# A change to a kernel

A Trainium2 kernel in raw Bass. Each change is traced through the code before it is run; then its result is given, and at the end why.

## The inputs

From the reference program:

~~~python
kernel_name = 'mk_adj_resnorm_d1_adj_r2_dda808'
_drawn_inputs = setup_inputs
def setup_inputs(seed: int=0):
    np.random.seed(seed)
    _w = jnp.asarray
    def _rec_inputs():
        import jax
        import jax.numpy as jnp
        _gk = jax.random.key(seed)
        x = -0.001003 + 1 * jax.random.normal(jax.random.fold_in(_gk, 1), (64, 128, 384), jnp.float32)
        _a = jax.random.bernoulli(jax.random.fold_in(_gk, 2), 0.0625, (64, 128, 128))
        _a = jnp.logical_or(_a, jnp.swapaxes(_a, -1, -2))
        _a = jnp.logical_or(_a, jnp.eye(128, dtype=bool))
        adj = _a.astype(jnp.int32)
        return (x, adj)
    x, adj = _rec_inputs()
    def _L0_gnn_setup():
        import jax, jax.numpy as jnp
        import numpy as np
        B, L, H = (8, 128, 384)
        R = 128
        NUM_REL = 80
        NUM_BASE = NUM_REL // 2
        key = jax.random.key(seed)
        ks = jax.random.split(key, 12)
        s = 0.02
        E = jax.random.normal(ks[3], (NUM_REL, R), jnp.float32) * s
        E = E.at[0].set(0.0)
        return {'hidden_states': jax.random.normal(ks[0], (B, L, H), jnp.float32), 'heads': jax.random.randint(ks[1], (B, L, L), 0, 2), 'rels': jax.random.randint(ks[2], (B, L, L), 0, NUM_BASE), 'E': E, 'Wadj': jax.random.normal(ks[4], (H, H), jnp.float32) * s, 'badj': jnp.zeros((H,), jnp.float32), 'Wrev': jax.random.normal(ks[5], (H, H), jnp.float32) * s, 'brev': jnp.zeros((H,), jnp.float32), 'Wself': jax.random.normal(ks[6], (H, H), jnp.float32) * s, 'bself': jnp.zeros((H,), jnp.float32), 'Wr': jax.random.normal(ks[7], (H, R), jnp.float32) * s, 'br': jnp.zeros((H,), jnp.float32), 'Wrr': jax.random.normal(ks[8], (H, R), jnp.float32) * s, 'brr': jnp.zeros((H,), jnp.float32)}
    _L0_gnn_all = _L0_gnn_setup()
    _L0_gnn_in = {k: v for k, v in _L0_gnn_all.items() if k in ('E', 'Wadj', 'badj', 'Wrev', 'brev', 'Wself', 'bself', 'Wr', 'br', 'Wrr', 'brr')}
    del _L0_gnn_all
    return {'x': x, 'adj': adj, 'L0_gnn_E': _L0_gnn_in['E'], 'L0_gnn_Wadj': _L0_gnn_in['Wadj'], 'L0_gnn_badj': _L0_gnn_in['badj'], 'L0_gnn_Wrev': _L0_gnn_in['Wrev'], 'L0_gnn_brev': _L0_gnn_in['brev'], 'L0_gnn_Wself': _L0_gnn_in['Wself'], 'L0_gnn_bself': _L0_gnn_in['bself'], 'L0_gnn_Wr': _L0_gnn_in['Wr'], 'L0_gnn_br': _L0_gnn_in['br'], 'L0_gnn_Wrr': _L0_gnn_in['Wrr'], 'L0_gnn_brr': _L0_gnn_in['brr']}
def setup_inputs(seed=0):
    import zlib
    import numpy as np
    out = dict(_drawn_inputs(seed))
    spreads = {'L0_gnn_badj': (0.0, 0.1),
     'L0_gnn_brev': (0.0, 0.1),
     'L0_gnn_bself': (0.0, 0.1),
     'L0_gnn_br': (0.0, 0.1),
     'L0_gnn_brr': (0.0, 0.1)}
    factors = {}
    for name, (base, spread) in spreads.items():
        noise = np.random.default_rng([zlib.crc32(name.encode()), seed]).standard_normal(out[name].shape)
        drawn = base * np.exp(spread * noise) if base else spread * noise
        out[name] = jnp.asarray(drawn.astype(out[name].dtype))
    for name, factor in factors.items():
        out[name] = (out[name] * factor).astype(out[name].dtype)
    return out
~~~

## The kernel

This version passes the check below. Parts that the changes do not touch are left out, as marked.

~~~python
from contextlib import ExitStack
import concourse.bass as bass
from concourse import mybir
fp32 = mybir.dt.float32
fp32r = mybir.dt.float32r
i32 = mybir.dt.int32
ALU = mybir.AluOpType
ACT = mybir.ActivationFunctionType
AX = mybir.AxisListType
B, N, H = 64, 128, 384
R = 128
NUM_REL, NUM_BASE = 80, 40
P = 128
HC = H // P
G = 4
NG = B // G
UNROLL = 2 * G
ITERS = B // UNROLL
EPS = 1e-5
# ... lines 20 to 48 stand in the diff
    with ExitStack() as ctx:
        def sb(name, shape, dt=fp32):
            return ctx.enter_context(nc.sbuf_tensor(name, shape, dt))
        def sem(name):
# ... lines 53 to 59 stand in the diff
        w_nb = sb("w_nb", [P, HC, H])
        nb_hi = sb("nb_hi", [P, HC, H], fp32r)
# ... lines 62 to 73 stand in the diff
        adj_in = [sb(f"adj_in{s}", [P, G, N], i32) for s in range(2)]
        a_r = [sb(f"a_r{s}", [P, G, N], fp32r) for s in range(2)]
        t_sum = [sb(f"t_sum{s}", [P, G, H]) for s in range(2)]
        y_out = [sb(f"y_out{s}", [P, G, H]) for s in range(2)]
        factors = [sb(f"factors{s}", [KB, G, N], fp32r) for s in range(2)]
        deg = [sb(f"deg{s}", [P, G]) for s in range(2)]
        inv_deg = [sb(f"inv_deg{s}", [P, G]) for s in range(2)]
# ... lines 81 to 87 left out
        odd_scratch = sb("odd_scratch", [P, G, N])
        x_hi = [sb(f"x_hi{s}", [P, HC * N], fp32r) for s in range(2)]
        x_lo = [sb(f"x_lo{s}", [P, HC * N], fp32r) for s in range(2)]
# ... lines 91 to 94 left out
        odd = sb("odd", [P, 2])
        odd_sum = sb("odd_sum", [P, 1])
        verdict = sb("verdict", [P, 1])
        flag = sb("flag", [1, 1], i32)
# ... lines 99 to 109 left out
        g_z = [sb(f"g_z{s}", [P, H]) for s in range(2)]
        g_t = sb("g_t", [P, H])
        g_stats = sb("g_stats", [P, 6])
        g_mv = sb("g_mv", [P, 5])
# ... lines 114 to 119 stand in the diff
        ps_z = banks[2:4]
        ps_s = banks[4:6]
        ps_c = banks[6:8]
# ... lines 123 to 138 stand in the diff
        xt_done = sem("xt_done")
        x_hi_done = sem("x_hi_done")
        x_lo_done = sem("x_lo_done")
        z_done = sem("z_done")
# ... lines 143 to 145 left out
        ctx_done = sem("ctx_done")
        resid_done = sem("resid_done")
        s_done = sem("s_done")
        t_done = sem("t_done")
        stats_done = sem("stats_done")
        y_done = sem("y_done")
        cast_done = sem("cast_done")
        at_done = sem("at_done")
        odd_done = sem("odd_done")
        odd_summed = sem("odd_summed")
        deg_row_done = sem("deg_row_done")
        factors_done = sem("factors_done")
        deg_done = sem("deg_done")
        deg_max_done = sem("deg_max_done")
        inv_deg_done = sem("inv_deg_done")
        moments_done = sem("moments_done")
        var_eps_done = sem("var_eps_done")
        root_done = sem("root_done")
# ... lines 164 to 173 stand in the diff
        g_act = sem("g_act")
        g_stored = sem("g_stored")
        class At:
            def __init__(self, it, k):
                self.it, self.k = it, k
                self.fixed = isinstance(it, int)
                self.slot, self.j, self.gslot = k % 2, k % G, (k // G) % 2
            def __add__(self, n):
# ... lines 182 to 187 stand in the diff
                return self.it * (UNROLL // G) + (self.k // G + 1 + n)
            def group_exists(self, n=0):
                return not self.fixed or 0 <= self.it * (UNROLL // G) + self.k // G + n < NG
            def transfers(self, n=0):
                return self.it * 16 + 16 * ((self.k // G + n) // 2 + 1)
        def wait(eng, s, count):
            if not isinstance(count, int) or count > 0:
                eng.wait_ge(s, count)
        def run_steps(eng, step, first, last):
            for k in range(first, UNROLL):
                step(At(0, k))
            with eng.Fori(1, ITERS - 1) as it:
                for k in range(UNROLL):
                    step(At(it, k))
            for k in range(last + 1 - UNROLL * (ITERS - 1)):
                step(At(ITERS - 1, k))
        G_COUNTED, G_COPIED, G_VAR, G_DVE = 22, 26, 37, 43
        block = ctx.enter_context(nc.Block())
# ... lines 206 to 214 stand in the diff
                s = at.gslot
                loads, stores = at.group_exists(2), at.group_exists(-1)
                to_load = at.group(1) if at.fixed else sp.snap(at.group(1))
                to_store = at.group(-2) if at.fixed else sp.snap(at.group(-2))
                if loads:
                    wait(sp, cast_done, at.group())
                    wait(sp, deg_done, at.group())
                    sp.dma_start(adj_in[s][:, :, :], dram(adj_groups, to_load)).then_inc(adj_loaded[s], 16)
                    wait(sp, resid_done, at.graphs(G - 1))
                    sp.dma_start(x_in[s][:, :, :], dram(x_groups, to_load)).then_inc(x_loaded[s], 16)
                if stores:
                    wait(sp, y_done, at.graphs(-1))
# ... lines 227 to 265 stand in the diff
                        last = nc.tensor.transpose(ps_xt[:, c * N:(c + 1) * N],
                                                   x_in[nxt.gslot][:, nxt.j, c * P:(c + 1) * P], ident)
                    last.then_inc(xt_done, 1)
                prev = at + -1
                if prev.exists():
                    wait(pe, z_hi_done, prev.graphs())
                    wait(pe, ctx_done, prev.graphs(-2))
                    a = a_r[prev.gslot][:, prev.j, :]
                    nc.tensor.matmul(ps_c[prev.slot][:, 0:H], a, z_hi[prev.slot][:, :], start=True, stop=False)
# ... lines 275 to 323 stand in the diff
                    for c in range(HC):
                        nc.tensor.transpose(banks[0][:, c * N:(c + 1) * N], gx[:, c * P:(c + 1) * P], ident)
                    nc.tensor.transpose(banks[1][:, 0:N], g_a[:, :], ident).then_inc(g_pe, 1)
                    pe.wait_ge(g_dve, b * G_DVE + G_COUNTED)
                    for s in range(2):
                        nc.tensor.transpose(banks[2 + s][0:NUM_REL + 1, 0:N], g_cnt[s][:, :], ident)
                    for s, w in enumerate((w_adj, w_rev)):
# ... lines 331 to 337 stand in the diff
                    nc.tensor.matmul(banks[6][:, 0:H], g_at[:, :], g_z[0][:, :], start=True, stop=True)
                    nc.tensor.matmul(banks[7][:, 0:H], g_a[:, :], g_z[1][:, :], start=True, stop=True)
# ... lines 340 to 366 stand in the diff
                    if done.j == 0:
                        wait(act, rstd_done, done.group())
                        wait(act, shift_done, done.group())
                        wait(act, stored[done.gslot], done.transfers(-2))
                    nc.scalar.activation(y_out[done.gslot][:, done.j, :], t_sum[done.gslot][:, done.j, :],
                                         ACT.Identity, bias=shift[done.gslot][:, done.j:done.j + 1],
                                         scale=rstd[done.gslot][:, done.j:done.j + 1]).then_inc(y_done, 1)
                if at.j == 2 and at.group_exists(-1):
                    s = 1 - at.gslot
                    wait(act, var_eps_done, at.group(-1))
                    nc.scalar.activation(root[s][:, :], var_eps[s][:, :], ACT.Sqrt).then_inc(root_done, 1)
                if at.exists():
                    wait(act, z_done, at.graphs())
                    wait(act, c_done, at.graphs(-2))
                    nc.scalar.copy(z_hi[at.slot][:, :], ps_z[at.slot][:, 0:H]).then_inc(z_hi_done, 1)
                nxt = at + 1
                if nxt.exists():
# ... lines 384 to 389 stand in the diff
                    if prev.j == 0:
                        wait(act, inv_deg_done, prev.group())
                    wait(act, resid_done, prev.graphs(-2))
                    nc.scalar.activation(ctx_sb[prev.slot][:, :], ps_c[prev.slot][:, 0:H], ACT.Copy,
                                         scale=inv_deg[prev.gslot][:, prev.j:prev.j + 1]).then_inc(ctx_done, 1)
            run_steps(act, step, -1, B - 1 + NORM_LAG)
            act.wait_ge(flag_ready, 1)
# ... lines 397 to 401 left out
        def _(pool):
            def step(at):
                cast = at.j == 0 and at.group_exists(1)
                s, nxt, prev = 1 - at.gslot, at + G, at + -1
                if cast:
                    wait(pool, adj_loaded[s], nxt.transfers())
                    wait(pool, c_done, at.graphs(-1))
                    wait(pool, odd_done, at.group(-1))
                if prev.exists():
                    wait(pool, t_done, prev.graphs(-2))
                    wait(pool, ctx_done, prev.graphs())
                    nc.gpsimd.tensor_tensor(resid[prev.slot][:, :], ctx_sb[prev.slot][:, :],
                                            x_in[prev.gslot][:, prev.j, :], ALU.add).then_inc(resid_done, 1)
                if cast:
                    nc.gpsimd.tensor_copy(a_r[s][:, :, :], adj_in[s][:, :, :]).then_inc(cast_done, 1)
            run_steps(pool, step, -4, B)
        def general(dve, b):
# ... lines 419 to 433 left out
            v(g_tmp[:, :], g_at[:, :], float(NUM_BASE), float(NUM_REL - 1), ALU.add, ALU.min)
            v(g_idx[:, 1, :], g_at[:, :], 0.0, None, ALU.is_gt)
            link(nc.vector.tensor_tensor(g_idx[:, 1, :], g_idx[:, 1, :], g_tmp[:, :], ALU.mult))
# ... lines 437 to 443 stand in the diff
                link(nc.vector.tensor_reduce(g_cnt[s][:, NUM_REL:NUM_REL + 1], a[:, :], AX.X, ALU.add))
                d = g_cnt[s][:, NUM_REL:NUM_REL + 1]
                v(g_inv[:, s:s + 1], d, 0.0, None, ALU.is_le)
# ... lines 447 to 476 left out
            v(g_ln[:, 5:6], g_ln[:, 4:5], -0.5, 1.5, ALU.mult, ALU.add)
            link(nc.vector.tensor_tensor(g_ln[:, 6:7], g_ln[:, 5:6], g_ln[:, 2:3], ALU.mult))
            v(g_y[:, :], g_t[:, :], g_mv[:, 0:1], g_ln[:, 6:7], ALU.subtract, ALU.mult)
# ... lines 480 to 505 stand in the diff
                    s = old.gslot
                    wait(dve, resid_done, old.graphs())
                    wait(dve, s_done, old.graphs())
                    wait(dve, y_done, old.graphs(-UNROLL - min(old.k, 0)))
                    nc.vector.tensor_tensor(t_sum[s][:, old.j, :], ps_s[old.slot][:, 0:H], resid[old.slot][:, :],
                                            ALU.add).then_inc(t_done, 1)
                if at.exists():
                    wait(dve, z_hi_done, at.graphs())
                    nc.vector.tensor_tensor(z_lo[at.slot][:, :], ps_z[at.slot][:, 0:H],
                                            z_hi[at.slot][:, :].bitcast(fp32), ALU.subtract).then_inc(z_lo_done, 1)
                nxt = at + 1
                if nxt.exists():
                    wait(dve, x_hi_done, nxt.graphs())
                    wait(dve, s_done, nxt.graphs(-2))
                    nc.vector.tensor_tensor(x_lo[nxt.slot][:, :], ps_xt[:, 0:HC * N],
                                            x_hi[nxt.slot][:, :].bitcast(fp32), ALU.subtract).then_inc(x_lo_done, 1)
                if old.exists():
                    wait(dve, t_done, old.graphs())
                    nc.vector.bn_stats(stats[old.gslot][:, old.j, :],
                                       t_sum[old.gslot][:, old.j, :]).then_inc(stats_done, 1)
                if at.j == 0 and at.group_exists():
                    s = at.gslot
                    wait(dve, at_done, at.group())
                    nc.vector.scalar_tensor_tensor(out=odd_scratch[:, :, :],
                                                   in0=ps_chk[:, :].rearrange("p (j n) -> p j n", j=G), scalar=0.0,
                                                   in1=a_r[s][:, :, :].bitcast(fp32), op0=ALU.is_gt,
# ... lines 532 to 537 stand in the diff
                    s = 1 - at.gslot
                    wait(dve, stats_done, at.graphs(-2))
                    m, st, steps = moments[s], stats[s], 5 * at.group(-1)
                    nc.vector.tensor_tensor(m[:, 0, :], st[:, :, 1], st[:, :, 4], ALU.add).then_inc(moments_done, 1)
                    nc.vector.tensor_tensor(m[:, 1, :], st[:, :, 1], st[:, :, 4], ALU.subtract).then_inc(moments_done, 1)
                    nc.vector.tensor_tensor(m[:, 2, :], st[:, :, 2], st[:, :, 5], ALU.add).then_inc(moments_done, 1)
                    wait(dve, moments_done, steps - 3)
                    nc.vector.tensor_tensor(m[:, 3, :], m[:, 1, :], m[:, 1, :], ALU.mult).then_inc(moments_done, 1)
                    wait(dve, moments_done, steps - 2)
                    nc.vector.tensor_scalar(m[:, 4, :], m[:, 2, :], 1.0 / H, EPS, ALU.mult, ALU.add).then_inc(moments_done, 1)
                    wait(dve, moments_done, steps)
                    nc.vector.scalar_tensor_tensor(out=var_eps[s][:, :], in0=m[:, 3, :], scalar=0.25, in1=m[:, 4, :],
                                                   op0=ALU.mult, op1=ALU.add).then_inc(var_eps_done, 1)
                if at.j == 2 and at.group_exists(-1):
                    s = 1 - at.gslot
                    w, steps = newton[s], 4 * at.group(-1)
                    wait(dve, root_done, at.group(-1))
                    nc.vector.reciprocal(w[:, 0, :], root[s][:, :]).then_inc(newton_done, 1)
                    wait(dve, newton_done, steps - 3)
# ... lines 557 to 560 left out
                    nc.vector.tensor_scalar(w[:, 3, :], w[:, 2, :], -0.5, 1.5, ALU.mult, ALU.add).then_inc(newton_done, 1)
                    wait(dve, newton_done, steps)
                    nc.vector.tensor_tensor(rstd[s][:, :], w[:, 3, :], w[:, 0, :], ALU.mult).then_inc(rstd_done, 1)
# ... lines 564 to 590 stand in the diff
           L0_gnn_Wr, L0_gnn_br, L0_gnn_Wrr, L0_gnn_brr):
    import numpy as np
# ... lines 593 to 605 stand in the diff
               for name, a in arrays.items()}
    out = nc.dram_tensor("out", (B, N, H), fp32, kind="ExternalOutput").ap()
    graph_layer(nc, out=out, **tensors)
    return run_bass_kernel_spmd(nc, [arrays], core_ids=[0]).results[0]["out"]
~~~

## The check

Each version is built for the chip and then run in the instruction-level simulator with its race detector on. The run must end, and the outputs must be finite and agree with the reference within bounds. A version can fail by a data race, a semaphore race, a deadlock, NaN or inf, wrong values, a read of memory that it has not written, or a refusal by the build. The simulator fills memory that was never written with NaN and refuses most reads of bytes that still belong to an earlier tile. The race detector takes semaphore waits and drains, with what follows from them, as order. Queue order serves between TensorE's matmuls and transposes, except in the row-tile case below; on another engine it does not order a compute instruction's write after an earlier compute instruction's read, whatever the distance. It also counts as data races, when nothing orders them, two engines on one PSUM bank and 32-partition quadrant, reads included; two matmuls from different row tiles of one tiling mode into one bank and quadrant; and two Pool instructions in which different Q7 cores both read or both write the same 16 partitions, the cores being counted from each operand's start partition. A wait on an engine's compute instruction covers its earlier compute instructions. Most reads of SBUF or PSUM bytes last written under another tensor's name are refused, padding included.

## Change 1, to the kernel above

~~~diff
--- before.py
+++ after.py
@@ -20,29 +20,25 @@
 NORM_LAG = 7
 KB = 64
 LOW = 32
-C_ID, C_IOTA = 0, P
-C_SEL_R = C_IOTA + NUM_REL
-C_SEL_RR = C_SEL_R + KB
-C_SEL_B = C_SEL_RR + KB
-C_LIM = C_SEL_B + KB
-C_ONE = C_LIM + 2
-C_END = C_ONE + P
+C_ID = 0
+C_SEL = C_ID + P
+C_LIM = C_SEL + KB
+C_END = C_LIM + 2
+R_E, R_WR, R_WRR, R_END = 0, NUM_REL, NUM_REL + H, NUM_REL + 2 * H
+B_ADJ, B_REV, B_SELF, B_R, B_RR = range(5)
 def constants():
     import numpy as np
     t = np.zeros((P, C_END), np.float32)
     t[:, C_ID:C_ID + P] = np.eye(P)
-    t[:, C_IOTA:C_IOTA + NUM_REL] = np.arange(NUM_REL)
-    t[:, C_ONE:C_ONE + P] = 1.0
     for m in (0, LOW):
-        t[[1, NUM_REL], C_SEL_R + m] = 1.0
-        t[[NUM_BASE + 1, NUM_REL], C_SEL_RR + m] = 1.0
-        t[2, C_SEL_B + m + 1] = 1.0
-        t[[0, 1], C_SEL_B + m + 2] = 1.0
+        t[[B_R, B_RR], C_SEL + m] = 1.0
+        t[B_SELF, C_SEL + m + 1] = 1.0
+        t[[B_ADJ, B_REV], C_SEL + m + 2] = 1.0
         t[m, C_LIM:C_LIM + 2] = 0.0, N
         t[m + 1, C_LIM:C_LIM + 2] = 1.0, 1.0
         t[m + 2, C_LIM:C_LIM + 2] = 0.0, 1.0
-    return t
-def graph_layer(nc, x, adj, ET, WadjT, badj, WrevT, brev, WselfT, bself, WrT, br, WrrT, brr, table, out):
+    return t, np.tile(np.arange(NUM_REL, dtype=np.float32), (P, 1))
+def graph_layer(nc, x, adj, WadjT, WrevT, WselfT, rel_weights, bias_rows, table, count_to_80, out):
     x_groups = x.rearrange("(g e) i h -> g i e h", e=G)
     adj_groups = adj.rearrange("(g e) i j -> g i e j", e=G)
     out_groups = out.rearrange("(g e) i h -> g i e h", e=G)
@@ -53,7 +49,9 @@
             return ctx.enter_context(nc.semaphore(name))
         tab = sb("tab", [P, C_END])
         ident = tab[:, C_ID:C_ID + P]
+        ones = sb("ones", [P, P])
         ones_r = sb("ones_r", [P, P], fp32r)
+        ident_r = sb("ident_r", [P, P], fp32r)
         w_adj = sb("w_adj", [P, HC, H])
         w_rev = sb("w_rev", [P, HC, H])
         w_self = sb("w_self", [P, HC, H])
@@ -62,12 +60,9 @@
         nb_lo = sb("nb_lo", [P, HC, H], fp32r)
         self_hi = sb("self_hi", [P, HC, H], fp32r)
         self_lo = sb("self_lo", [P, HC, H], fp32r)
-        e_t = sb("e_t", [R, NUM_REL])
-        wr_t = sb("wr_t", [R, H])
-        wrr_t = sb("wrr_t", [R, H])
-        ew_r = sb("ew_r", [NUM_REL + 1, H])
-        ew_rr = sb("ew_rr", [NUM_REL + 1, H])
-        biases = sb("biases", [3, H])
+        rel = sb("rel", [R, R_END])
+        e_sel = sb("e_sel", [R, 2, KB])
+        biases = sb("biases", [5, H])
         bias_all = sb("bias_all", [KB, H], fp32r)
         bias_rhs = sb("bias_rhs", [KB, H], fp32r)
         x_in = [sb(f"x_in{s}", [P, G, H]) for s in range(2)]
@@ -114,6 +109,9 @@
         g_ln = sb("g_ln", [P, 8])
         g_y = sb("g_y", [P, H])
         g_bias = sb("g_bias", [1, 3, H])
+        g_iota = sb("g_iota", [P, NUM_REL])
+        ew_r = sb("ew_r", [NUM_REL + 1, H])
+        ew_rr = sb("ew_rr", [NUM_REL + 1, H])
         banks = [ctx.enter_context(nc.psum_tensor(f"bank{i}", [P, 512], fp32)) for i in range(8)]
         ps_xt = banks[0]
         ps_chk = banks[1]
@@ -123,16 +121,19 @@
         table_in = sem("table_in")
         nb_w_in = sem("nb_w_in")
         self_w_in = sem("self_w_in")
-        rel_w_in = sem("rel_w_in")
+        rel_in = sem("rel_in")
+        first_x_loaded = sem("first_x_loaded")
         x_loaded = [sem(f"x_loaded{s}") for s in range(2)]
         adj_loaded = [sem(f"adj_loaded{s}") for s in range(2)]
         stored = [sem(f"stored{s}") for s in range(2)]
-        setup_dve = sem("setup_dve")
-        nb_split = sem("nb_split")
-        self_split = sem("self_split")
+        nb_sum_done = sem("nb_sum_done")
+        nb_hi_done = sem("nb_hi_done")
+        nb_lo_done = sem("nb_lo_done")
         self_hi_done = sem("self_hi_done")
-        ones_ready = sem("ones_ready")
-        ew_ready = sem("ew_ready")
+        self_lo_done = sem("self_lo_done")
+        consts_ready = sem("consts_ready")
+        e_sel_zero = sem("e_sel_zero")
+        e_sel_ready = sem("e_sel_ready")
         bias_summed = sem("bias_summed")
         bias_hi_done = sem("bias_hi_done")
         bias_ready = sem("bias_ready")
@@ -164,10 +165,14 @@
         newton_done = sem("newton_done")
         rstd_done = sem("rstd_done")
         shift_done = sem("shift_done")
-        verdict_steps = sem("verdict_steps")
+        odd_cleared = sem("odd_cleared")
         verdict_ready = sem("verdict_ready")
         verdict_summed = sem("verdict_summed")
         flag_ready = sem("flag_ready")
+        g_setup_in = sem("g_setup_in")
+        g_setup_pe = sem("g_setup_pe")
+        g_setup_dve = sem("g_setup_dve")
+        last_stored = sem("last_stored")
         g_loaded = sem("g_loaded")
         g_pe = sem("g_pe")
         g_dve = sem("g_dve")
@@ -182,6 +187,8 @@
                 return At(self.it, self.k + n)
             def exists(self):
                 return not self.fixed or 0 <= UNROLL * self.it + self.k < B
+            def is_graph(self, b):
+                return self.fixed and UNROLL * self.it + self.k == b
             def graphs(self, n=0):
                 return self.it * UNROLL + (self.k + 1 + n)
             def group(self, n=0):
@@ -206,9 +213,13 @@
         @block.sync
         def _(sp):
             sp.dma_start(tab[:, :], table).then_inc(table_in, 16)
-            for g in range(2):
-                sp.dma_start(x_in[g][:, :, :], x_groups[g]).then_inc(x_loaded[g], 16)
-                sp.dma_start(adj_in[g][:, :, :], adj_groups[g]).then_inc(adj_loaded[g], 16)
+            sp.dma_start(x_in[0][:, 0:1, :], x_groups[0][:, 0:1, :]).then_inc(first_x_loaded, 16)
+            sp.dma_start(adj_in[0][:, :, :], adj_groups[0]).then_inc(adj_loaded[0], 16)
+            sp.dma_start(x_in[0][:, 1:G, :], x_groups[0][:, 1:G, :]).then_inc(x_loaded[0], 16)
+            sp.dma_start(rel[:, :], rel_weights).then_inc(rel_in, 16)
+            sp.dma_start(biases[:, :], bias_rows).then_inc(rel_in, 16)
+            sp.dma_start(adj_in[1][:, :, :], adj_groups[1]).then_inc(adj_loaded[1], 16)
+            sp.dma_start(x_in[1][:, :, :], x_groups[1]).then_inc(x_loaded[1], 16)
             def step(at):
                 if at.j:
                     return
@@ -227,39 +238,63 @@
                     sp.dma_start(dram(out_groups, to_store), y_out[1 - s][:, :, :]).then_inc(stored[1 - s], 16)
             def dram(t, i):
                 return t[i] if isinstance(i, int) else t[bass.ds(i, 1)].squeeze(0)
-            run_steps(sp, step, 0, B)
+            run_steps(sp, step, 0, B - 1)
+            for j in range(G):
+                b = B - G + j
+                sp.wait_ge(y_done, b + 1)
+                sp.dma_start(out[b], y_out[(NG - 1) % 2][:, j, :]).then_inc(last_stored, 16)
+            sp.wait_ge(flag_ready, 1)
+            general_needed = sp.value_load(flag[0:1, 0:1], min_val=0, max_val=P) > 0
             for s in range(2):
-                sp.wait_ge(stored[s], 16 * NG // 2)
-            sp.wait_ge(flag_ready, 1)
-            with sp.If(sp.value_load(flag[0:1, 0:1], min_val=0, max_val=P) > 0):
+                sp.wait_ge(stored[s], 16 * len(range(s, NG - 1, 2)))
+            sp.wait_ge(last_stored, 16 * G)
+            with sp.If(general_needed):
+                sp.dma_start(g_iota[:, :], count_to_80).then_inc(g_setup_in, 16)
+                for dst, row in ((ew_r[NUM_REL:NUM_REL + 1, :], B_R), (ew_rr[NUM_REL:NUM_REL + 1, :], B_RR),
+                                 (g_bias[:, 0, :], B_ADJ), (g_bias[:, 1, :], B_REV), (g_bias[:, 2, :], B_SELF)):
+                    sp.dma_start(dst, bias_rows[row:row + 1, :]).then_inc(g_setup_in, 16)
                 with sp.Fori(0, B) as b:
-                    sp.wait_ge(g_stored, b * 16)
                     sp.dma_start(gx[:, :], x[bass.ds(b, 1)].squeeze(0)).then_inc(g_loaded, 16)
                     sp.dma_start(gadj[:, :], adj[bass.ds(b, 1)].squeeze(0)).then_inc(g_loaded, 16)
                     sp.wait_ge(g_dve, (b + 1) * G_DVE)
                     sp.dma_start(out[bass.ds(b, 1)].squeeze(0), g_y[:, :]).then_inc(g_stored, 16)
-                sp.wait_ge(g_stored, B * 16)
+                    sp.wait_ge(g_stored, (b + 1) * 16)
+                    sp.wait_ge(g_setup_in, 16 * 6)
         @block.tensor
         def _(pe):
-            def products(bank, rhs_hi, rhs_lo, x_slot, more=None):
-                terms = [(x_hi, rhs_hi), (x_hi, rhs_lo), (x_lo, rhs_hi)]
+            def products(bank, slot, w_hi, w_lo, before, closed):
+                terms = [(x_hi, w_hi), (x_hi, w_lo), (x_lo, w_hi)]
                 for n, (lhs, rhs) in enumerate(terms):
-                    if lhs is x_lo and more is not None:
-                        more()
                     for c in range(HC):
-                        last = nc.tensor.matmul(bank[:, 0:H], lhs[x_slot][:, c * N:(c + 1) * N], rhs[:, c, :],
-                                                start=(n == 0 and c == 0), stop=(n == len(terms) - 1 and c == HC - 1))
+                        before(n, c)
+                        last = nc.tensor.matmul(bank[:, 0:H], lhs[slot][:, c * N:(c + 1) * N], rhs[:, c, :],
+                                                start=(n == 0 and c == 0),
+                                                stop=(closed and n == len(terms) - 1 and c == HC - 1))
                 return last
+            def degree_rows(of):
+                wait(pe, cast_done, of.group())
+                wait(pe, odd_done, of.group(-1))
+                nc.tensor.matmul(ps_chk[:, :], ones_r[:, :], a_r[of.gslot][:, :, :],
+                                 start=True, stop=True).then_inc(deg_row_done, 1)
             def step(at):
                 g = at.gslot
                 if at.exists():
                     wait(pe, x_hi_done, at.graphs())
                     wait(pe, z_lo_done, at.graphs(-2))
-                    products(ps_z[at.slot], nb_hi, nb_lo, at.slot,
-                             lambda: wait(pe, x_lo_done, at.graphs())).then_inc(z_done, 1)
+                    def before(term, c):
+                        if at.is_graph(0) and term == 0:
+                            wait(pe, nb_hi_done, c + 1)
+                        if at.is_graph(0) and term == 1:
+                            wait(pe, nb_lo_done, c + 1)
+                        if term == 2 and c == 0:
+                            wait(pe, x_lo_done, at.graphs())
+                    products(ps_z[at.slot], at.slot, nb_hi, nb_lo, before, True).then_inc(z_done, 1)
                 nxt = at + 1
                 if nxt.exists():
-                    if nxt.j == 0:
+                    if nxt.is_graph(0):
+                        wait(pe, table_in, 16)
+                        wait(pe, first_x_loaded, 16)
+                    elif nxt.j == 0 or nxt.is_graph(1):
                         wait(pe, x_loaded[nxt.gslot], nxt.transfers())
                     wait(pe, x_lo_done, nxt.graphs(-1))
                     for c in range(HC):
@@ -275,49 +310,50 @@
                     wait(pe, z_lo_done, prev.graphs())
                     nc.tensor.matmul(ps_c[prev.slot][:, 0:H], a, z_lo[prev.slot][:, :],
                                      start=False, stop=True).then_inc(c_done, 1)
-                if at.j == 0 and at.group_exists():
-                    wait(pe, factors_done, at.group())
-                    for j in range(G):
-                        last = nc.tensor.transpose(ps_chk[:, j * N:(j + 1) * N], a_r[g][:, j, :].bitcast(fp32), ident)
-                    last.then_inc(at_done, 1)
-                if at.j == 2 and at.group_exists(1):
-                    wait(pe, cast_done, at.group(1))
-                    wait(pe, odd_done, at.group())
-                    nc.tensor.matmul(ps_chk[:, :], ones_r[:, :], a_r[1 - g][:, :, :],
-                                     start=True, stop=True).then_inc(deg_row_done, 1)
+                if at.j == 2 and at.group_exists(1) and not at.is_graph(-2):
+                    degree_rows(at + G)
                 if at.exists():
                     wait(pe, t_done, at.graphs(-2))
+                    if at.is_graph(1):
+                        wait(pe, bias_ready, 2)
+                    def before(term, c):
+                        if at.is_graph(0) and term == 0:
+                            wait(pe, self_hi_done, c + 1)
+                        if at.is_graph(0) and term == 1:
+                            wait(pe, self_lo_done, c + 1)
+                    bank = ps_s[at.slot]
+                    products(bank, at.slot, self_hi, self_lo, before, False)
+                    if at.is_graph(0):
+                        pe.wait_ge(e_sel_ready, 2)
+                        pe.wait_ge(rel_in, 32)
+                        bias_bank = ps_s[1][0:KB, 0:H]
+                        nc.tensor.matmul(bias_bank, e_sel[:, 0, :], rel[:, R_WR:R_WR + H], start=True, stop=False)
+                        nc.tensor.matmul(bias_bank, e_sel[:, 1, :], rel[:, R_WRR:R_WRR + H], start=False, stop=False)
+                        nc.tensor.matmul(bias_bank, tab[0:5, C_SEL:C_SEL + KB], biases[:, :],
+                                         start=False, stop=True).then_inc(bias_summed, 1)
+                        degree_rows(at)
+                    if at.is_graph(0):
+                        wait(pe, bias_ready, 2)
                     if at.j == 0:
                         wait(pe, factors_done, at.group())
-                    bank = ps_s[at.slot]
-                    nc.tensor.matmul(bank[:, 0:H], factors[g][:, at.j, :], bias_rhs[:, :], start=True, stop=False)
-                    for n, (lhs, rhs) in enumerate([(x_hi, self_hi), (x_hi, self_lo), (x_lo, self_hi)]):
-                        for c in range(HC):
-                            last = nc.tensor.matmul(bank[:, 0:H], lhs[at.slot][:, c * N:(c + 1) * N], rhs[:, c, :],
-                                                    start=False, stop=(n == 2 and c == HC - 1))
-                    last.then_inc(s_done, 1)
-            pe.wait_ge(rel_w_in, 16 * 10)
-            nc.tensor.matmul(ps_z[0][0:NUM_REL, 0:H], e_t[:, :], wr_t[:, :], start=True, stop=True)
-            nc.tensor.matmul(ps_z[1][0:NUM_REL, 0:H], e_t[:, :], wrr_t[:, :],
-                             start=True, stop=True).then_inc(setup_dve, 1)
-            pe.wait_ge(ew_ready, 2)
-            pe.wait_ge(table_in, 16)
-            nc.tensor.matmul(ps_s[0][0:KB, 0:H], tab[0:NUM_REL + 1, C_SEL_R:C_SEL_R + KB], ew_r[:, :],
-                             start=True, stop=False)
-            nc.tensor.matmul(ps_s[0][0:KB, 0:H], tab[0:NUM_REL + 1, C_SEL_RR:C_SEL_RR + KB], ew_rr[:, :],
-                             start=False, stop=False)
-            nc.tensor.matmul(ps_s[0][0:KB, 0:H], tab[0:3, C_SEL_B:C_SEL_B + KB], biases[:, :],
-                             start=False, stop=True).then_inc(bias_summed, 1)
-            pe.wait_ge(ones_ready, 1)
-            pe.wait_ge(bias_ready, 2)
-            pe.wait_ge(nb_split, 2)
-            pe.wait_ge(self_split, 1)
+                    nc.tensor.matmul(bank[:, 0:H], factors[g][:, at.j, :], bias_rhs[:, :],
+                                     start=False, stop=True).then_inc(s_done, 1)
+                if at.j == 0 and at.group_exists():
+                    for j in range(G):
+                        last = nc.tensor.matmul(ps_chk[:, j * N:(j + 1) * N], a_r[g][:, j, :], ident_r[:, :],
+                                                start=True, stop=True)
+                    last.then_inc(at_done, 1)
+            pe.wait_ge(consts_ready, 2)
             run_steps(pe, step, -2, B)
             pe.wait_ge(verdict_ready, 1)
-            nc.tensor.matmul(ps_chk[0:1, 0:1], verdict[:, 0:1], tab[:, C_ONE:C_ONE + 1],
+            nc.tensor.matmul(ps_chk[0:1, 0:1], verdict[:, 0:1], ones[:, 0:1],
                              start=True, stop=True).then_inc(verdict_summed, 1)
             pe.wait_ge(flag_ready, 1)
             with pe.If(pe.value_load(flag[0:1, 0:1], min_val=0, max_val=P) > 0):
+                for s, w in enumerate((R_WR, R_WRR)):
+                    nc.tensor.matmul(banks[2 + s][0:NUM_REL, 0:H], rel[:, R_E:R_E + NUM_REL], rel[:, w:w + H],
+                                     start=True, stop=True).then_inc(g_setup_pe, 1)
+                pe.wait_ge(g_setup_dve, 2)
                 with pe.Fori(0, B) as b:
                     pe.wait_ge(g_loaded, (b + 1) * 32)
                     pe.wait_ge(g_dve, b * G_DVE + 1)
@@ -331,7 +367,7 @@
                         for c in range(HC):
                             nc.tensor.matmul(banks[4 + s][:, 0:H], g_xt[:, c * N:(c + 1) * N], w[:, c, :],
                                              start=(c == 0), stop=False)
-                        last = nc.tensor.matmul(banks[4 + s][:, 0:H], tab[0:1, C_ONE:C_ONE + P], g_bias[:, s, :],
+                        last = nc.tensor.matmul(banks[4 + s][:, 0:H], ones[0:1, :], g_bias[:, s, :],
                                                 start=False, stop=True)
                     last.then_inc(g_pe, 1)
                     pe.wait_ge(g_dve, b * G_DVE + G_COPIED)
@@ -340,27 +376,24 @@
                     for c in range(HC):
                         nc.tensor.matmul(banks[0][:, 0:H], g_xt[:, c * N:(c + 1) * N], w_self[:, c, :],
                                          start=(c == 0), stop=False)
-                    nc.tensor.matmul(banks[0][:, 0:H], tab[0:1, C_ONE:C_ONE + P], g_bias[:, 2, :],
+                    nc.tensor.matmul(banks[0][:, 0:H], ones[0:1, :], g_bias[:, 2, :],
                                      start=False, stop=False)
                     nc.tensor.matmul(banks[0][:, 0:H], g_cnt_t[0][:, :], ew_r[:, :], start=False, stop=False)
                     nc.tensor.matmul(banks[0][:, 0:H], g_cnt_t[1][:, :], ew_rr[:, :],
                                      start=False, stop=True).then_inc(g_pe, 1)
         @block.scalar
         def _(act):
-            act.dma_start(w_adj[:, :, :], WadjT.rearrange("(c p) o -> p c o", p=P)).then_inc(nb_w_in, 16)
-            act.dma_start(w_rev[:, :, :], WrevT.rearrange("(c p) o -> p c o", p=P)).then_inc(nb_w_in, 16)
-            for dst, src in ((e_t[:, :], ET), (wr_t[:, :], WrT), (wrr_t[:, :], WrrT),
-                             (ew_r[NUM_REL:NUM_REL + 1, :], br), (ew_rr[NUM_REL:NUM_REL + 1, :], brr),
-                             (biases[0:1, :], badj), (biases[1:2, :], brev), (biases[2:3, :], bself)):
-                act.dma_start(dst, src).then_inc(rel_w_in, 16)
-            for s, src in enumerate((badj, brev)):
-                act.dma_start(g_bias[:, s, :], src).then_inc(rel_w_in, 16)
-            act.dma_start(g_bias[:, 2, :], bself).then_inc(self_w_in, 16)
-            act.dma_start(w_self[:, :, :], WselfT.rearrange("(c p) o -> p c o", p=P)).then_inc(self_w_in, 16)
-            act.wait_ge(bias_summed, 1)
-            nc.scalar.copy(bias_all[:, :], ps_s[0][0:KB, 0:H]).then_inc(bias_hi_done, 1)
-            act.wait_ge(self_w_in, 32)
-            nc.scalar.copy(self_hi[:, :, :], w_self[:, :, :]).then_inc(self_hi_done, 1)
+            by_chunk = "(c p) o -> p c o"
+            act.dma_start(w_adj[:, :, :], WadjT.rearrange(by_chunk, p=P)).then_inc(nb_w_in, 16)
+            act.dma_start(w_rev[:, :, :], WrevT.rearrange(by_chunk, p=P)).then_inc(nb_w_in, 16)
+            act.dma_start(w_self[:, :, :], WselfT.rearrange(by_chunk, p=P)).then_inc(self_w_in, 16)
+            def high_parts():
+                for c in range(HC):
+                    act.wait_ge(nb_sum_done, c + 1)
+                    nc.scalar.copy(nb_hi[:, c, :], w_nb[:, c, :]).then_inc(nb_hi_done, 1)
+                act.wait_ge(self_w_in, 16)
+                for c in range(HC):
+                    nc.scalar.copy(self_hi[:, c, :], w_self[:, c, :]).then_inc(self_hi_done, 1)
             def step(at):
                 done = at + -NORM_LAG
                 if done.exists():
@@ -384,6 +417,11 @@
                     wait(act, xt_done, nxt.graphs())
                     wait(act, s_done, nxt.graphs(-2))
                     nc.scalar.copy(x_hi[nxt.slot][:, :], ps_xt[:, 0:HC * N]).then_inc(x_hi_done, 1)
+                if at.is_graph(-1):
+                    high_parts()
+                if at.is_graph(0):
+                    act.wait_ge(bias_summed, 1)
+                    nc.scalar.copy(bias_all[:, :], ps_s[1][0:KB, 0:H]).then_inc(bias_hi_done, 1)
                 prev = at + -1
                 if prev.exists():
                     wait(act, c_done, prev.graphs())
@@ -437,7 +475,7 @@
             for s, a in enumerate((g_a, g_at)):
                 def over_c(t):
                     return t.unsqueeze(1).to_broadcast([P, NUM_REL, N])
-                iota = tab[:, C_IOTA:C_IOTA + NUM_REL].unsqueeze(2).to_broadcast([P, NUM_REL, N])
+                iota = g_iota[:, :].unsqueeze(2).to_broadcast([P, NUM_REL, N])
                 link(nc.vector.tensor_tensor(g_hot[:, :, :], over_c(g_idx[:, s, :]), iota, ALU.is_equal))
                 link(nc.vector.tensor_tensor(g_hot[:, :, :], g_hot[:, :, :], over_c(a[:, :]), ALU.mult))
                 link(nc.vector.tensor_reduce(g_cnt[s][:, 0:NUM_REL], g_hot[:, :, :], AX.X, ALU.add))
@@ -480,26 +518,50 @@
             assert n[0] == G_DVE
         @block.vector
         def _(dve):
-            nc.vector.memset(odd_sum[:, :], 0.0).then_inc(verdict_steps, 1)
+            nc.vector.memset(odd_sum[:, :], 0.0).then_inc(odd_cleared, 1)
+            nc.vector.memset(ones[:, :], 1.0).then_inc(odd_cleared, 1)
+            nc.vector.memset(e_sel[:, :, :], 0.0).then_inc(e_sel_zero, 1)
+            dve.wait_ge(odd_cleared, 2)
+            nc.vector.tensor_copy(ones_r[:, :], ones[:, :]).then_inc(consts_ready, 1)
             dve.wait_ge(table_in, 16)
-            nc.vector.tensor_copy(ones_r[:, :], tab[:, C_ONE:C_ONE + P]).then_inc(ones_ready, 1)
-            dve.wait_ge(nb_w_in, 32)
-            nc.vector.tensor_tensor(w_nb[:, :, :], w_adj[:, :, :], w_rev[:, :, :], ALU.add).then_inc(verdict_steps, 1)
-            dve.wait_ge(verdict_steps, 2)
-            nc.vector.tensor_copy(nb_hi[:, :, :], w_nb[:, :, :]).then_inc(nb_split, 1)
-            dve.wait_ge(nb_split, 1)
-            nc.vector.tensor_tensor(nb_lo[:, :, :], w_nb[:, :, :], nb_hi[:, :, :].bitcast(fp32),
-                                    ALU.subtract).then_inc(nb_split, 1)
-            dve.wait_ge(setup_dve, 1)
-            nc.vector.tensor_copy(ew_r[0:NUM_REL, :], ps_z[0][0:NUM_REL, 0:H]).then_inc(ew_ready, 1)
-            nc.vector.tensor_copy(ew_rr[0:NUM_REL, :], ps_z[1][0:NUM_REL, 0:H]).then_inc(ew_ready, 1)
-            dve.wait_ge(bias_hi_done, 1)
-            nc.vector.tensor_copy(bias_rhs[0:LOW, :], bias_all[0:LOW, :].bitcast(fp32)).then_inc(bias_ready, 1)
-            nc.vector.tensor_tensor(bias_rhs[LOW:KB, :], ps_s[0][LOW:KB, 0:H], bias_all[LOW:KB, :].bitcast(fp32),
-                                    ALU.subtract).then_inc(bias_ready, 1)
-            dve.wait_ge(self_hi_done, 1)
-            nc.vector.tensor_tensor(self_lo[:, :, :], w_self[:, :, :], self_hi[:, :, :].bitcast(fp32),
-                                    ALU.subtract).then_inc(self_split, 1)
+            nc.vector.tensor_copy(ident_r[:, :], ident).then_inc(consts_ready, 1)
+            def weights():
+                dve.wait_ge(nb_w_in, 32)
+                for c in range(HC):
+                    nc.vector.tensor_tensor(w_nb[:, c, :], w_adj[:, c, :], w_rev[:, c, :],
+                                            ALU.add).then_inc(nb_sum_done, 1)
+                for c in range(HC):
+                    dve.wait_ge(nb_hi_done, c + 1)
+                    nc.vector.tensor_tensor(nb_lo[:, c, :], w_nb[:, c, :], nb_hi[:, c, :].bitcast(fp32),
+                                            ALU.subtract).then_inc(nb_lo_done, 1)
+                for c in range(HC):
+                    dve.wait_ge(self_hi_done, c + 1)
+                    nc.vector.tensor_tensor(self_lo[:, c, :], w_self[:, c, :], self_hi[:, c, :].bitcast(fp32),
+                                            ALU.subtract).then_inc(self_lo_done, 1)
+            def bias_side():
+                dve.wait_ge(rel_in, 32)
+                dve.wait_ge(e_sel_zero, 1)
+                for s, row in enumerate((1, NUM_BASE + 1)):
+                    nc.vector.tensor_copy(e_sel[:, s, 0:LOW + 1:LOW],
+                                          rel[:, R_E + row:R_E + row + 1].to_broadcast([R, 2])).then_inc(e_sel_ready, 1)
+                dve.wait_ge(bias_hi_done, 1)
+                nc.vector.tensor_copy(bias_rhs[0:LOW, :], bias_all[0:LOW, :].bitcast(fp32)).then_inc(bias_ready, 1)
+                nc.vector.tensor_tensor(bias_rhs[LOW:KB, :], ps_s[1][LOW:KB, 0:H], bias_all[LOW:KB, :].bitcast(fp32),
+                                        ALU.subtract).then_inc(bias_ready, 1)
+            def degrees(of):
+                s = of.gslot
+                wait(dve, adj_loaded[s], of.transfers())
+                nc.vector.tensor_reduce(deg[s][:, :], adj_in[s][:, :, :], AX.X, ALU.add).then_inc(deg_done, 1)
+                wait(dve, deg_row_done, of.group())
+                wait(dve, s_done, of.graphs(-1 - G - of.j))
+                nc.vector.tensor_scalar(factors[s][:, :, :], ps_chk[0:KB, :].rearrange("p (j n) -> p j n", j=G),
+                                        tab[0:KB, C_LIM:C_LIM + 1], tab[0:KB, C_LIM + 1:C_LIM + 2],
+                                        ALU.max, ALU.min).then_inc(factors_done, 1)
+                wait(dve, deg_done, of.group())
+                nc.vector.tensor_scalar(deg[s][:, :], deg[s][:, :], 1.0, None, ALU.max).then_inc(deg_max_done, 1)
+                wait(dve, deg_max_done, of.group())
+                wait(dve, ctx_done, of.graphs(-1 - G - of.j))
+                nc.vector.reciprocal(inv_deg[s][:, :], deg[s][:, :]).then_inc(inv_deg_done, 1)
             def step(at):
                 old = at + -2
                 if old.exists():
@@ -532,6 +594,7 @@
                                                    op1=ALU.not_equal, accum_out=odd[:, s:s + 1]).then_inc(odd_done, 1)
                     wait(dve, odd_done, at.group())
                     wait(dve, odd_summed, at.group(-1))
+                    wait(dve, odd_cleared, 2)
                     nc.vector.tensor_tensor(odd_sum[:, :], odd_sum[:, :], odd[:, s:s + 1],
                                             ALU.add).then_inc(odd_summed, 1)
                 if at.j == 1 and at.group_exists(-1):
@@ -564,27 +627,25 @@
                     wait(dve, rstd_done, at.group(-1))
                     nc.vector.scalar_tensor_tensor(out=shift[s][:, :], in0=moments[s][:, 0, :], scalar=-0.5,
                                                    in1=rstd[s][:, :], op0=ALU.mult, op1=ALU.mult).then_inc(shift_done, 1)
-                if at.j == 3 and at.group_exists(1):
-                    s = 1 - at.gslot
-                    wait(dve, adj_loaded[s], (at + G).transfers())
-                    nc.vector.tensor_reduce(deg[s][:, :], adj_in[s][:, :, :], AX.X, ALU.add).then_inc(deg_done, 1)
-                    wait(dve, deg_row_done, at.group(1))
-                    wait(dve, s_done, at.graphs(-G))
-                    nc.vector.tensor_scalar(factors[s][:, :, :], ps_chk[0:KB, :].rearrange("p (j n) -> p j n", j=G),
-                                            tab[0:KB, C_LIM:C_LIM + 1], tab[0:KB, C_LIM + 1:C_LIM + 2],
-                                            ALU.max, ALU.min).then_inc(factors_done, 1)
-                    wait(dve, deg_done, at.group(1))
-                    nc.vector.tensor_scalar(deg[s][:, :], deg[s][:, :], 1.0, None, ALU.max).then_inc(deg_max_done, 1)
-                    wait(dve, deg_max_done, at.group(1))
-                    wait(dve, ctx_done, at.graphs(-G))
-                    nc.vector.reciprocal(inv_deg[s][:, :], deg[s][:, :]).then_inc(inv_deg_done, 1)
+                if at.is_graph(-1):
+                    weights()
+                if at.is_graph(0):
+                    bias_side()
+                    degrees(at)
+                if at.j == 3 and at.group_exists(1) and not at.is_graph(-1):
+                    degrees(at + 1)
+                if at.is_graph(B - G + 1):
+                    dve.wait_ge(odd_summed, NG)
+                    nc.vector.tensor_scalar(verdict[:, :], odd_sum[:, :], 0.0, None, ALU.is_gt).then_inc(verdict_ready, 1)
             run_steps(dve, step, -2, B + 2)
-            dve.wait_ge(odd_summed, NG)
-            nc.vector.tensor_scalar(verdict[:, :], odd_sum[:, :], 0.0, None, ALU.is_gt).then_inc(verdict_ready, 1)
             dve.wait_ge(verdict_summed, 1)
             nc.vector.tensor_copy(flag[:, :], ps_chk[0:1, 0:1]).then_inc(flag_ready, 1)
             dve.wait_ge(flag_ready, 1)
             with dve.If(dve.value_load(flag[0:1, 0:1], min_val=0, max_val=P) > 0):
+                for s, t in enumerate((ew_r, ew_rr)):
+                    dve.wait_ge(g_setup_pe, s + 1)
+                    nc.vector.tensor_copy(t[0:NUM_REL, :], banks[2 + s][0:NUM_REL, 0:H]).then_inc(g_setup_dve, 1)
+                dve.wait_ge(g_setup_in, 16 * 6)
                 with dve.Fori(0, B) as b:
                     general(dve, b)
 def kernel(x, adj, L0_gnn_E, L0_gnn_Wadj, L0_gnn_badj, L0_gnn_Wrev, L0_gnn_brev, L0_gnn_Wself, L0_gnn_bself,
@@ -593,13 +654,12 @@
     import concourse.bacc as bacc
     from concourse.bass_utils import run_bass_kernel_spmd
     arrays = {"x": x, "adj": adj}
-    for name, a in (("E", L0_gnn_E), ("Wadj", L0_gnn_Wadj), ("Wrev", L0_gnn_Wrev), ("Wself", L0_gnn_Wself),
-                    ("Wr", L0_gnn_Wr), ("Wrr", L0_gnn_Wrr)):
-        arrays[name + "T"] = np.asarray(a).T
-    for name, a in (("badj", L0_gnn_badj), ("brev", L0_gnn_brev), ("bself", L0_gnn_bself),
-                    ("br", L0_gnn_br), ("brr", L0_gnn_brr)):
-        arrays[name] = np.asarray(a).reshape(1, H)
-    arrays["table"] = constants()
+    for name, a in (("WadjT", L0_gnn_Wadj), ("WrevT", L0_gnn_Wrev), ("WselfT", L0_gnn_Wself)):
+        arrays[name] = np.asarray(a).T
+    arrays["rel_weights"] = np.concatenate([np.asarray(a).T for a in (L0_gnn_E, L0_gnn_Wr, L0_gnn_Wrr)], axis=1)
+    arrays["bias_rows"] = np.stack([np.asarray(a) for a in (L0_gnn_badj, L0_gnn_brev, L0_gnn_bself,
+                                                            L0_gnn_br, L0_gnn_brr)])
+    arrays["table"], arrays["count_to_80"] = constants()
     nc = bacc.Bacc("TRN2", target_bir_lowering=False, num_devices=1)
     arrays = {name: np.ascontiguousarray(a) for name, a in arrays.items()}
     tensors = {name: nc.dram_tensor(name, a.shape, mybir.dt.from_np(a.dtype), kind="ExternalInput").ap()
~~~

### Trace

1. The hunks in order.
- Constants: `C_IOTA`, the three `C_SEL_*` blocks and `C_ONE` leave `tab`. One `C_SEL` over five bias rows stays.
- Buffers: `ones`, `ident_r`, `rel` and `e_sel` [128,2,64] are added, and `biases` becomes [5,H]. `g_iota`, `ew_r` and `ew_rr` now serve the general path only.
- Semaphores: new per-chunk ones `nb_sum_done`, `nb_hi_done`, `nb_lo_done` and `self_lo_done`, and also `consts_ready`, `e_sel_zero`, `e_sel_ready`, `odd_cleared`, `g_setup_*` and `last_stored`.
- `At.is_graph` is added.
- SP: graph 0 of `x` is loaded alone. The last group is stored as four DMAs. The fallback gets its own setup loads.
- PE: `products` and `degree_rows` are reshaped. The bias product moves into step 0. The `at_done` transposes become matmuls with `ident_r` and move to the end of the step.
- ACT: the high parts move into step -1 and the copy of `bias_all` into step 0.
- DVE: `weights()` goes into step -1, and `bias_side()` and `degrees(at)` go at the end of step 0. The verdict goes into step B-3.
- Host: inputs are concatenated and stacked.

2. SP tail. `run_steps(sp, step, 0, B - 1)` gives 64 - 56 = 8 closing steps, k = 0..7 at it = 7. At k = 4, `group()` is 16 and `to_store` is 14, so group 14 is the last one stored in the loop. Groups 0, 2, ..., 14 make 8 stores on `stored[0]`, and 1, ..., 13 make 7 on `stored[1]`. The lengths of `range(0,15,2)` and `range(1,15,2)` are 8 and 7. Graphs 60..63 come from `y_out[1]` behind `y_done` 61..64. The counts agree.

3. Start of DVE. `ones` is read by the `ones_r` copy after `dve.wait_ge(odd_cleared, 2)`. `ident_r` reads `tab` after `table_in` reaches 16. PE waits for `consts_ready` 2 before its steps. Each new constant is written before its first read.

4. Step -1 (k = -1, it = 0, j = 3, fixed). PE waits for `table_in` and `first_x_loaded`, transposes graph 0 into bank 0 and raises `xt_done` to 1. ACT copies `x_hi[0]`, then runs `high_parts()`, which waits for `nb_sum_done` 1..3. DVE waits for `x_hi_done` 1, writes `x_lo[0]`, then `weights()` raises `nb_sum_done` three times before it waits for `nb_hi_done`. Is there a cycle between ACT and DVE here? ACT's x_hi copy precedes its waits for the sums, and DVE produces every sum before it needs a high part. Both come out of step -1.

5. The reads inside `weights()`. `nb_lo` reads `w_nb` written by DVE itself, and the Trainium skill (VectorE page) warns that the DRAIN does not make such a read safe. The wait for `nb_hi_done` c+1 closes it, because that ACT copy followed `nb_sum_done` c+1. `self_lo` gets the DMA'd `w_self` through ACT's `self_w_in` wait and `self_hi_done`.

6. Is group 0's degree work done exactly once? DVE at k = -1 has `at.j == 3 and at.group_exists(1)` true, and `not at.is_graph(-1)` excludes it. PE at k = -2 excludes its own with `not at.is_graph(-2)`. So all of group 0's `deg_row_done`, `factors_done` and `inv_deg_done` now depend on step 0. In the middle, DVE at k = 3 calls `degrees(at + 1)` with of.k = 4: group 1, slot 1, `s_done` against 4 + 1 - 5 = 0. That equals the old `at.graphs(-G)`.

7. PE step 0 in issue order. It waits for `x_hi_done` 1, `nb_hi_done` 1..3, `nb_lo_done` 1..3 and `x_lo_done` 1, and raises `z_done` to 1. It then waits for `x_loaded[0]` 16, transposes graph 1 and raises `xt_done` to 2. `prev` does not exist. Next come the self products into `ps_s[0]`, behind `self_hi_done` and `self_lo_done` 1..3, which steps 4 and 5 supply. Then:
`pe.wait_ge(e_sel_ready, 2)`
Only after it come the bias product, `degree_rows(at)`, the wait for `bias_ready` 2, the wait for `factors_done` 1, `s_done`, and last of all the matmuls with `last.then_inc(at_done, 1)`.

8. Who raises `e_sel_ready`? Only the two `tensor_copy` instructions in `bias_side()` on DVE. The memset before the steps raises `e_sel_zero`, a different name. `bias_side()` is called under `if at.is_graph(0):` near the end of DVE's `step`.

9. DVE step 0 in issue order. `old` does not exist. It waits for `z_hi_done` 1, which ACT gives after `z_done` 1, and writes `z_lo[0]`. It waits for `x_hi_done` 2, which ACT gives after `xt_done` 2, and writes `x_lo[1]`. Then comes the unchanged block:
`if at.j == 0 and at.group_exists():`
`wait(dve, at_done, at.group())`
With k = 0 and it = 0, j is 0, `group_exists()` tests 0 <= 0 < 16, and `group()` is 0*2 + (0 + 1) = 1. The count is positive, so `wait` issues `at_done >= 1`. The calls to `bias_side()` and `degrees(at)` stand behind this wait in DVE's stream.

10. Could an earlier `at_done` meet it? The only increment stands at the end of the PE step under `at.j == 0 and at.group_exists()`. The PE steps before 0 are k = -2 and -1, with j = 2 and 3. So the first one is in PE step 0, behind `e_sel_ready` 2. PE waits for DVE's `bias_side()`, while DVE waits for PE's `at_done`. The cycle closes whatever the timing. Even without `e_sel_ready`, PE would wait before `at_done` for `bias_ready` 2 and `factors_done` 1, both of which DVE gives only after the same wait.

11. The other engines in that state. ACT after `x_hi[1]` in step 0 waits for `bias_summed` 1, which PE never reaches. Pool at k = 0 waits for the cast of group 1, including `c_done` at `graphs(-1)` = 0, which is skipped, and `odd_done` at 0, also skipped. Its next residual needs `ctx_done`, which never comes. SP waits for `deg_done` 1. None of them can free the pair.

12. Anything met before the stall? The `at_done` matmuls use `a_r` and `ident_r`, both fp32r, each with a 128-column output into bank 1. `e_sel[:, s, 0:LOW + 1:LOW]` names columns 0 and 32, matching the [R, 2] broadcast. `rel_in` is awaited only at 32, the total of its two DMAs. The bias bank `ps_s[1]` is first used by graph 1, which waits for `bias_ready` 2. The `x_in[0]` pieces are disjoint and have separate semaphores. The start of the kernel shows no unordered access, and net SBUF growth is about 512 bytes per partition.

13. Weighing. The split loads, chunked weights and tail stores hold. The certain fault is the circular wait in step 0: DVE on `at_done` 1 ahead of `bias_side()`, PE on `e_sel_ready` 2 ahead of the `at_done` matmuls. It occurs on every schedule and before any output is stored. The forecast is a deadlock.

Verdict before the run: it deadlocks (chance of passing: 3 in 100).

### Result

The version deadlocked.

~~~text
DeadlockException: Deadlock detected!
simulate(): machine quiescent with 10 timeline(s) still parked — deadlock:
  Core 0: DVE waits for PE, PE waits for DVE.
  The program has branches, so an instruction said to be still to come may never run.
  Core 0: DVE is stuck at I-1652 (TensorScalarPtr, kernel.py:591): at_done (Sem136) is 0 and must be >= 1. PE I-252 (Matmult, kernel.py:343) would add 1, but comes 10 instructions after I-240, where PE is stuck; 5 more instructions would add to it.
  Core 0: PE is stuck at I-240 (EventSemaphore, just before kernel.py:330): e_sel_ready (Sem118) is 0 and must be >= 2. DVE I-1658 (TensorCopy, kernel.py:545) would add 1, but comes 4 instructions after I-1652, where DVE is stuck; 1 more instruction would add to it.
  Core 0: SP is stuck at I-62 (DMACopy, kernel.py:233): deg_done (Sem141) is 0 and must be >= 1. DVE I-1664 (TensorReduce, kernel.py:554) would add 1, but comes 8 instructions after I-1652, where DVE is stuck; 5 more instructions would add to it.
  Core 0: PL is stuck at I-1498 (TensorTensor, kernel.py:451): ctx_done (Sem129) is 0 and must be >= 1. ACT I-1168 (Activation, kernel.py:431) would add 1, but comes 5 instructions after 
~~~

## Trying a fix

Steps 8 to 10 found it: DVE stops at `at_done` 0 of 1, and the `bias_side()` call behind that wait would give the `e_sel_ready` 2 on which PE stops before its `at_done` matmuls. `degrees(at)` must move ahead of the wait too, for `factors_done`.

~~~diff
--- before.py
+++ after.py
@@ -586,4 +586,7 @@
                     nc.vector.bn_stats(stats[old.gslot][:, old.j, :],
                                        t_sum[old.gslot][:, old.j, :]).then_inc(stats_done, 1)
+                if at.is_graph(0):
+                    bias_side()
+                    degrees(at)
                 if at.j == 0 and at.group_exists():
                     s = at.gslot
@@ -630,7 +633,4 @@
                 if at.is_graph(-1):
                     weights()
-                if at.is_graph(0):
-                    bias_side()
-                    degrees(at)
                 if at.j == 3 and at.group_exists(1) and not at.is_graph(-1):
                     degrees(at + 1)
~~~

In step 0 DVE now gives `e_sel_ready` 2, `bias_ready` 2 and `factors_done` 1 before it waits for `at_done`. What those calls need, `bias_hi_done` and `deg_row_done` 1, PE and ACT supply without `at_done`; `cast_done` 1 comes from Pool's step -4. Bank 1 is rewritten only after `factors_done`. No count or buffer changes. The remaining risk is a fault later in the rewrite, such as the tail or the build of the fallback, which the deadlock hid. Chance of passing: 85 in 100.

The patched version passed the check.

The pass bears out the cause and shows no second fault, in the simulator and not on a chip. The deadlock came in the run, after the build, so it could not have hidden a refusal of the fallback by the build. The printed `adj` is symmetric with entries 0 and 1, so `flag` is 0 and the pass does not run the fallback. The patch is a cure: both calls now precede `wait(dve, at_done, at.group())`, and no wait is added or dropped. It gives up no part of the change. Any place in step 0 behind the `x_lo` subtraction and ahead of that wait would do as well.

## Why change 1 failed

The deciding rule comes from the code: each engine reaches its waits in its own stream order, and two waits that each stand ahead of the other's increment close a cycle. Before the change the bias work preceded the steps, and group 0's `factors_done` came at DVE k = -1, ahead of the same wait. A chip would hang too. The Trainium skill (Debugging Trainium Hangs) lists an unsatisfiable set of semaphore waits as a cause.

The trace in hindsight. The forecast of a deadlock was right. Steps 9 and 10 decided it, and both hold but for the word "unchanged" in step 9: the change adds `wait(dve, odd_cleared, 2)` to that block, behind the `at_done` wait, which itself is unchanged. The message also bears out step 11 on SP and Pool. Removing the `e_sel_ready` wait alone, as step 10 considers, was not run. The recounts hold: 8 and 7 loop stores, `s_done` 4 + 1 - 5 = 0, and growth of 512 bytes (-1344 for `tab`, +512 each for `ones`, `ident_r` and `e_sel`, +320 for `g_iota`). The stalled run never reached the tail stores of step 2; the patched version did, and passed.

To carry over. When setup work moves from before a software-pipelined loop into its first step, list each engine's waits and increments of that step in stream order, and check that no wait, moved or unchanged, stands ahead of an increment that another engine needs, directly or through further engines, before that wait can be met.
